# A change to a kernel

A Trainium2 kernel in Tile. Each change is traced through the code before it is run; then its result is given, and at the end why.

## The inputs

From the reference program:

~~~python
kernel_name = 'mk_metaformer_d2_conv_nhwc128_524ca1'
~~~

The reference program's inputs, by name, type and shape:

~~~text
x: float32 [4, 64, 64, 128]
L0_conv_w_qkv: float32 [128, 384]
L0_conv_w_out: float32 [128, 128]
L0_conv_b_out: float32 [128]
L0_ffn_W: float32 [128, 128]
L0_ffn_V: float32 [128, 128]
L0_ffn_gamma: float32 [128]
L0_ffn_beta: float32 [128]
L1_conv_in_proj_w: float32 [512, 128]
L1_conv_conv_w: float32 [256, 1, 3, 3]
L1_conv_conv_b: float32 [256]
L1_conv_x_proj_w: float32 [4, 40, 256]
L1_conv_dt_proj_w: float32 [4, 256, 8]
L1_conv_dt_proj_b: float32 [4, 256]
L1_conv_A_logs: float32 [1024, 16]
L1_conv_Ds: float32 [1024]
L1_conv_norm_g: float32 [256]
L1_conv_norm_b: float32 [256]
L1_conv_out_proj_w: float32 [128, 256]
L1_ffn_gate_w: float32 [64, 128]
L1_ffn_gate_b: float32 [64]
L1_ffn_weight1: float32 [64, 129, 512]
L1_ffn_weight2: float32 [64, 513, 128]
~~~

## The kernel

This version passes the check below. Parts that the changes do not touch are left out, as marked.

~~~python
from contextlib import ExitStack
import concourse.bass as bass
import concourse.tile as tile
from concourse import mybir
from concourse._compat import with_exitstack
from concourse.masks import make_identity
F32 = mybir.dt.float32
AF = mybir.ActivationFunctionType
ALU = mybir.AluOpType
AX = mybir.AxisListType
PSUM = bass.MemoryType.PSUM
DRAM = bass.MemoryType.DRAM
P = 128
B, HW, C = 4, 64, 128
L = HW * HW
CH = 512
NCH = L // CH
RPC = CH // HW
HEADS, DH = 4, 32
D, N, R, K = 256, 16, 8, 4
ND = D // P
NB, BLOCK = 4, 114
# ... lines 23 to 38 left out
    mean = ps.tile([P, CH], F32, tag="mm", name="ln_mean")
# ... lines 40 to 46 left out
    var = ps.tile([P, CH], F32, tag="mm", name="ln_var")
# ... lines 48 to 50 left out
    nc.scalar.activation(sd, var, AF.Sqrt, bias=eps)
# ... lines 52 to 54 left out
class Norms:
    def __init__(self, nc, cst, ident, channels, banks=4):
        self.nc, self.banks = nc, banks
        self.mean_of = constant(nc, cst, 1.0 / channels, "norm_mean", (P, P))
        self.mean_at = constant(nc, cst, 0.0, "norm_mean_at", (P, NCH // 4, 32))
        self.row = cst.tile([P, NCH // 4, P], F32, name="norm_row")
        for a in range(NCH // 4):
            nc.vector.memset(self.mean_at[:, a, a : a + 1], 1.0 / channels)
            for g in range(4):
                rows = slice(32 * g, 32 * g + 32)
                at = 32 * g + a
                nc.vector.tensor_copy(
                    self.row[rows, a, :], ident[rows, at : at + 1].to_broadcast([32, P])
                )
    def begin(self, ps, bufs):
        return ps.tile([P, CH], F32, tag="norm", name="norm_var", bufs=bufs)
# ... lines 71 to 74 left out
            mean = ps.tile([P, CH], F32, tag="mm", name="norm_mean_ps", bufs=self.banks)
# ... lines 76 to 91 left out
        self.nc.scalar.activation(r, var, AF.Sqrt, bias=eps)
        self.nc.vector.reciprocal(r, r)
        return r
    def scale(self, ps, r, a, centred):
        nc = self.nc
        step = 4 if self.banks > 3 else 2
        for first in range(0, 4, step):
# ... lines 99 to 101 left out
                each[g] = ps.tile([P, CH], F32, tag="mm", name="norm_each", bufs=self.banks)
# ... lines 103 to 124 left out
def attention_of_small(ctx, tc, a, x1, flag):
    nc = tc.nc
    cst = ctx.enter_context(tc.tile_pool(name="at_c", bufs=1))
    NJ = L // P
    RING = 8
    LATER = 3
    SUMMED = 8
    ident = cst.tile([P, P], F32, name="ident")
# ... lines 133 to 157 left out
    def prepare(b, ln_b, r, big, work, ps):
# ... lines 159 to 161 left out
        sums = work.tile([P, 2, NCH], F32, tag="sums", name="sums")
# ... lines 163 to 195 left out
    def attend(stream, work, ps):
        ring = work.tile([P, RING * HEADS, CH], F32, tag="ring", name="ring", bufs=1)
# ... lines 198 to 201 left out
        def scores(tag, size):
# ... lines 203 to 223 left out
            at = 0
# ... lines 225 to 252 left out
                nc.vector.tensor_add(total, chunk_state["first"], w)
# ... lines 254 to 291 left out
        turn = 0
        while ready or to_count or to_divide or to_project or later or not state["over"]:
# ... lines 294 to 297 left out
            if counting or (to_project and ending):
                slot = ps.tile([P, 3, CH], F32, tag="sb", name="sb")
                after = []
                if counting:
                    _, chunk_state, t, total = to_count.pop(0)
# ... lines 303 to 314 left out
            for tile_done in done:
                if added(*tile_done):
                    chunk_state, t, _ = tile_done
                    to_count.append((turn + LATER, chunk_state, t, chunk_state["total"]))
# ... lines 319 to 322 left out
            if to_divide and "o" in to_divide[0] and not now:
                divided(to_divide[0])
                to_project.append(to_divide.pop(0))
# ... lines 326 to 329 left out
    ):
        kept, ahead = [], centred(0, big, work, ps)
        for b in range(B):
# ... lines 333 to 335 left out
            kept.append(prepare(b, *now, big, work, ps))
        nc.vector.tensor_mul(largest[:, 2, :], largest[:, 0, :], largest[:, 1, :])
        pt = ps.tile([P, CH], F32, tag="qk", name="bound_ps")
# ... lines 339 to 341 left out
        pt = ps.tile([P, CH], F32, tag="qk", name="bound_t_ps")
# ... lines 343 to 351 left out
    ):
        def load(b):
            got = []
            for name, d in zip("qkv", kept[b]):
                t = big.tile(list(d.shape), F32, tag=name, name=f"{name}_at_{b}")
                nc.sync.dma_start(t, d)
                got.append(t)
            return got
        def stream():
            ahead = load(0)
            for b in range(B):
                q, k, v = ahead
                for c in range(NCH):
                    if c == 1 and b + 1 < B:
                        ahead = load(b + 1)
                    yield (dict(b=b, c=c, qk=(q, k), v=v),)
        attend(stream(), work, ps)
@with_exitstack
def attention_of_any(ctx, tc, a, x1):
    nc = tc.nc
    cst = ctx.enter_context(tc.tile_pool(name="at_c", bufs=1))
    big = ctx.enter_context(tc.tile_pool(name="at_b", bufs=2))
    work = ctx.enter_context(tc.tile_pool(name="at_w", bufs=2))
    dram = ctx.enter_context(tc.tile_pool(name="at_d", bufs=2, space=DRAM))
    ps = ctx.enter_context(tc.tile_pool(name="at_p", bufs=2, space=PSUM))
    ident = cst.tile([P, P], F32, name="ident")
# ... lines 378 to 385 left out
    NJ = L // P
    def load(b):
        x = big.tile([P, L], F32, tag="x", name=f"x_{b}")
        nc.sync.dma_start(x, a["x"][:, b * L : (b + 1) * L])
        ln = big.tile([P, L], F32, tag="ln", name=f"ln_{b}", bufs=1)
        for c in range(NCH):
            layer_norm(nc, ps, work, mean_of, [x[:, chunk(c)]], [ln[:, chunk(c)]], eps6)
        return x, ln
    def heads(b, p, ln):
# ... lines 395 to 399 left out
        ):
            t = big.tile([P, L], F32, tag=name, name=f"{name}_{b}_{p}")
            sums = work.tile([P, NCH], F32, tag="sums", name="sums")
            for c in range(NCH):
                pt = ps.tile([P, CH], F32, tag="mm", name="qk_ps")
# ... lines 405 to 407 left out
                nc.scalar.activation(
                    square, t[:, chunk(c)], AF.Square, accum_out=sums[:, c : c + 1]
                )
            norm = work.tile([P, 4], F32, tag="norm", name="norm")
            nc.vector.reduce_sum(norm[:, 0:1], sums, axis=AX.X)
# ... lines 413 to 416 left out
            got.append(t)
# ... lines 418 to 421 left out
    def values(b, p, ln):
        v = big.tile([P, NJ, 2, 2 * DH], F32, tag="v", name=f"v_{b}_{p}", bufs=1)
        nc.gpsimd.memset(v[:, :, :, DH:], 1.0)
        for g in range(NJ // 8):
            pt = ps.tile([P, 8, 2, DH], F32, tag="mm", name="v_ps")
# ... lines 427 to 436 left out
    def attend(b, p, x, q, k, v):
        part = work.tile([P, 2, NJ, NCH], F32, tag="part", name="part", bufs=1)
        for t in range(NJ):
            for c in range(NCH):
# ... lines 441 to 449 left out
                nc.vector.reduce_max(part[:, :, t, c], s, axis=AX.X)
        top = work.tile([P, 2, NJ], F32, tag="top", name="top")
        nc.vector.tensor_reduce(top, part, AX.X, ALU.max, negate=True)
        for i in range(2):
            pt = ps.tile([P, CH], F32, tag="mm", name="top_ps")
# ... lines 455 to 457 left out
            line = dram.tile([NJ, P], F32, tag="line", name="line")
# ... lines 459 to 463 left out
        for c in range(NCH):
            def weights(t):
# ... lines 466 to 475 left out
                nc.scalar.activation(w, s, AF.Exp)
# ... lines 477 to 498 left out
            pt = ps.tile([P, CH], F32, tag="mm", name="o_ps")
# ... lines 500 to 506 left out
    def finish(b, x):
        nc.sync.dma_start(x1[b], x)
    units = [(b, p) for b in range(B) for p in range(2)]
    x, ln = {}, {}
    x[0], ln[0] = load(0)
    ahead = heads(0, 0, ln[0])
    for n, (b, p) in enumerate(units):
        now = *ahead, values(b, p, ln[b])
        if n + 1 < len(units):
            nb, np_ = units[n + 1]
            if nb not in x:
                x[nb], ln[nb] = load(nb)
            ahead = heads(nb, np_, ln[nb])
        attend(b, p, x[b], *now)
        if p == 1:
            finish(b, x[b])
@with_exitstack
def rnn(ctx, tc, a, x1, x2):
    nc = tc.nc
    cst = ctx.enter_context(tc.tile_pool(name="rn_c", bufs=1))
    ident = cst.tile([P, P], F32, name="ident")
# ... lines 528 to 538 left out
    work = ctx.enter_context(tc.tile_pool(name="rn_w", bufs=2))
# ... lines 540 to 542 left out
    nc.scalar.activation(t[:, 0:1], mv[:, 1:2], AF.Sqrt, bias=eps5)
# ... lines 544 to 552 left out
    with tc.tile_pool(name="rn_p", bufs=2, space=PSUM) as ps:
        pt = ps.tile([P, CH], F32, tag="one", name="guess_ps", bufs=1)
# ... lines 555 to 557 left out
        for c in range(NCH):
            for b in range(B):
                nc.scalar.activation(
# ... lines 561 to 563 left out
                    bias=guess,
                )
            for sweep in range(SWEEPS):
                for b in range(B):
# ... lines 568 to 572 left out
                    if sweep + 1 < SWEEPS:
                        nc.scalar.activation(now, s, AF.Sigmoid)
                        continue
# ... lines 576 to 591 left out
        pt = ps.tile([P, CH], F32, tag="one", name="most_ps", bufs=1)
# ... lines 593 to 599 left out
def rnn_inputs(ctx, tc, a, x1, ident, eps5, z, stats):
    nc = tc.nc
    cst = ctx.enter_context(tc.tile_pool(name="ri_c", bufs=1))
    work = ctx.enter_context(tc.tile_pool(name="ri_w", bufs=2))
    ps = ctx.enter_context(tc.tile_pool(name="ri_p", bufs=2, space=PSUM))
    norms = Norms(nc, cst, ident, C)
    w_ffn = loaded(nc, cst, a["w_ffn"], "w_ffn")
    def centred(b):
        ln = work.tile([P, L], F32, tag="ln", name="ln_o")
        var = norms.begin(ps, 2)
        for n in range(NCH // 4):
            xs = []
            for c in range(4 * n, 4 * n + 4):
                x = work.tile([P, CH], F32, tag="x", name="x_wx", bufs=8)
                nc.sync.dma_start(x, x1[b][:, chunk(c)])
                xs.append([x])
# ... lines 616 to 618 left out
    for b in range(B):
# ... lines 620 to 622 left out
        for c in range(NCH):
            if c % 4 == 0:
                norms.scale(ps, r, c // 4, [[ln[:, chunk(c + g)]] for g in range(4)])
            pt = ps.tile([P, CH], F32, tag="wx", name="wx_ps")
            nc.tensor.matmul(pt, w_ffn, ln[:, chunk(c)], start=True, stop=True)
            nc.scalar.copy(z[:, b, chunk(c)], pt)
            nc.vector.bn_stats(stats[:, b * NCH + c, :], z[:, b, chunk(c)])
def one_by_one(tc, ident, vt, z, y, x1, x2):
# ... lines 631 to 634 left out
    ):
        steps = CH // B
        seq = z.rearrange("p b t -> p t b")
        done = y.rearrange("p b t -> p t b")
        for c in range(L // steps):
            pt = ps.tile([P, steps, B], F32, tag="step", name="step")
            nc.tensor.matmul(
                pt,
                ident,
                seq[:, c * steps : (c + 1) * steps, :],
# ... lines 645 to 648 left out
            for s in range(steps):
                t = c * steps + s
# ... lines 651 to 666 left out
def selective_scan(ctx, tc, a, x2, x3):
    dram = ctx.enter_context(tc.tile_pool(name="ss_d", bufs=1, space=DRAM))
    def stored(name):
        return [
            [dram.tile([P, ND, LP], F32, tag=f"{name}{b}{o}", name=f"{name}_{b}_{o}") for o in "rc"]
# ... lines 672 to 674 left out
    gates = [
        [dram.tile([P, ND, CH], F32, tag=f"z{b}{c}", name=f"z_{b}_{c}") for c in range(NCH)]
# ... lines 677 to 682 left out
def scan_inputs(ctx, tc, a, x2, us, gates):
    nc = tc.nc
    cst = ctx.enter_context(tc.tile_pool(name="si_c", bufs=1))
    big = ctx.enter_context(tc.tile_pool(name="si_b", bufs=1))
    work = ctx.enter_context(tc.tile_pool(name="si_w", bufs=2))
    ps = ctx.enter_context(tc.tile_pool(name="si_p", bufs=3, space=PSUM))
    ident = cst.tile([P, P], F32, name="ident")
# ... lines 690 to 700 left out
    for i in range(4):
        rows = slice(32 * i, 32 * i + 32)
# ... lines 703 to 708 left out
    def centred(b):
        ln = big.tile([P, L], F32, tag="ln", name=f"ln_{b}", bufs=2)
        var = norms.begin(ps, 1)
        for n in range(NCH // 4):
            xs = []
            for c in range(4 * n, 4 * n + 4):
                x = work.tile([P, CH], F32, tag="x", name="x", bufs=6)
                nc.sync.dma_start(x, x2[b][:, chunk(c)])
                xs.append([x])
            yield
            yield
            norms.centre(ps, work, var, n, xs, [[ln[:, chunk(4 * n + g)]] for g in range(4)])
            yield
            yield
        centres[b] = ln, norms.end(work, var, eps6)
    def projected(b):
        ln, r = centres[b]
        xin = xins[b] = big.tile([P, ND, L], F32, tag="xin", name=f"xin_{b}", bufs=2)
        for c in range(NCH):
            if c % 4 == 0:
                norms.scale(ps, r, c // 4, [[ln[:, chunk(c + g)]] for g in range(4)])
            z = work.tile([P, ND, CH], F32, tag="z", name="z")
            for h in range(2 * ND):
                pt = ps.tile([P, CH], F32, tag="mm", name="in_ps")
# ... lines 733 to 740 left out
            yield
    def convolved(b):
        for h in range(ND):
            u = big.tile([P, L], F32, tag="u", name=f"u_{b}", bufs=2)
            image = xins[b][:, h, :].rearrange("p (h w) -> p h w", w=HW)
            for c0 in range(0, NCH, 4):
                if b == B - 1 and c0:
                    pt = [ps.tile([P, CH], F32, tag="mm", name="conv_ps") for _ in range(3)]
                    pt.append(ps.tile([P, CH], F32, tag="norm", name="conv_ps", bufs=1))
# ... lines 750 to 752 left out
                for n, (dy, dx) in enumerate(taps):
                    left, right = max(0, -dx), min(HW, HW - dx)
                    for i in range(4):
                        first = (c0 + i) * RPC
                        top, end = max(first, -dy), min(first + RPC, HW - dy)
                        for r in range(4):
                            rows = slice(32 * r, 32 * r + 32)
                            to = pt[r][32 * i : 32 * i + 32, :].rearrange("p (h w) -> p h w", w=HW)
                            nc.tensor.matmul(
                                to[:, top - first : end - first, left:right],
# ... lines 763 to 767 left out
                for r in range(4):
                    for i in range(4):
                        rows = slice(32 * i, 32 * i + 32)
                        nc.scalar.activation(
# ... lines 772 to 774 left out
                            bias=b_conv[rows, h, r : r + 1],
                        )
                yield
# ... lines 778 to 782 left out
            for o, t in enumerate((u, by_columns)):
# ... lines 784 to 786 left out
    for _ in centred(0):
        pass
    for b in range(-1, B):
        others = [
            step(n)
            for step, n in ((projected, b + 1), (centred, b + 2))
            if n < B
        ]
        for _ in convolved(b) if b >= 0 else range(ND * NCH // 4):
            for _ in range(2):
                for other in others:
                    next(other, None)
        for other in others:
            for _ in other:
                pass
@with_exitstack
def scans(ctx, tc, a, us, ys):
    nc = tc.nc
    cst = ctx.enter_context(tc.tile_pool(name="sc_c", bufs=1))
    work = ctx.enter_context(tc.tile_pool(name="sc_w", bufs=2))
    dram = ctx.enter_context(tc.tile_pool(name="sc_d", bufs=4, space=DRAM))
    ps = ctx.enter_context(tc.tile_pool(name="sc_p", bufs=2, space=PSUM))
    T, W, NS, Q = BLOCK, NB * BLOCK, 4, N // 4
    NW = LP // W
    TILES = Q * NB
# ... lines 812 to 818 stand in the diff
    ident32 = cst.tile([P, 32], F32, name="ident32")
    fold = cst.tile([P, HALF], F32, name="fold")
    for i in range(4):
        rows = slice(32 * i, 32 * i + 32)
        nc.vector.tensor_copy(ident32[rows], ident[rows, rows])
    for i in range(2):
        rows = slice(HALF * i, HALF * i + HALF)
        nc.vector.tensor_copy(fold[rows], ident[rows, rows])
    w_x = loaded(nc, cst, a["w_x"], "w_x")
    w_dt = cst.tile([P, K, P], F32, name="w_dt")
    one = cst.tile([P, 1], F32, name="one")
    nc.vector.reduce_sum(one, ident[:, R : R + 1 + DT_ROWS[1] : DT_ROWS[1]], axis=AX.X)
    for h, row in enumerate(DT_ROWS):
        nc.sync.dma_start(w_dt[row : row + R + 1], a["w_dt"][:, :, h * P : (h + 1) * P])
    ds = loaded(nc, cst, a["ds"], "ds")
    na = loaded(nc, cst, a["a_logs"], "a_logs")
    nc.scalar.activation(na, na, AF.Exp)
    nc.vector.tensor_scalar_mul(na, na, -1.0)
    skip = cst.tile([P, ND], F32, name="skip")
    nc.vector.reduce_sum(skip, ds.rearrange("p k h -> p h k"), axis=AX.X)
    skips = cst.tile([P, ND, HALF], F32, name="skips")
    for h in range(ND):
        nc.vector.tensor_scalar_mul(skips[:, h], fold, skip[:, h : h + 1])
    decays = cst.tile([P, RINGS[0] * 2 * LANE + 1], F32, name="decays")
    nc.vector.memset(decays, 0.0)
    states = cst.tile([P, RINGS[1] * 2 * LANE], F32, name="states")
# ... lines 845 to 855 stand in the diff
        )
        return of, other.rearrange("p (i t) -> p i t", i=NB)
    class Window:
        def __init__(self, b, k, w):
            self.b, self.k, self.w = b, k, w
            self.tokens = slice(w * W, w * W + W)
            self.back = k >= 2
            self.first = w == (NW - 1 if self.back else 0)
            self.blocks = list(range(NB))[:: -1 if self.back else 1]
            self.data = slice(0, T) if self.back else slice(1, 1 + T)
            self.into = T if self.back else 0
            self.outof = 0 if self.back else T
        def order(self, ap):
# ... lines 869 to 953 stand in the diff
                .rearrange("p s (n o) -> p (s n) o", o=1)
# ... lines 955 to 1007 stand in the diff
            idle = 2 if self.block % 2 else 1
            v = self.v
            for s, quarter in enumerate(quarters):
                for h in range(ND):
                    first = 32 * ((self.block + 2 * h) % 4)
                    rows = slice(first, first + 32)
                    bank = self.db[:, SKIP + h * LANE :][:, :LANE]
                    at = v.data.start + quarter
                    b = v.b_other if h else v.b_diag
                    nc.tensor.matmul(
                        bank.rearrange("p (n t) -> p n t", n=4)[:, :, at : at + 32],
                        v.dtu[rows, h, s, :],
                        b[rows, s, 4 * self.q : 4 * self.q + 4, :],
                        start=True,
                        stop=True,
                    )
                if y is not None:
                    rows = slice(32 * idle, 32 * idle + 32)
                    nc.tensor.matmul(
                        y[:, idle // 2, :P], zeros[rows], zeros[rows], start=False, stop=False
                    )
        def edge(self, of, at):
            return of[:, : 2 * LANE].rearrange("p (h n t) -> p h n t", h=ND, t=T + 1)[:, :, :, at]
# ... lines 1031 to 1045 stand in the diff
            nc.vector.tensor_tensor_scan(
                order(self.slot(states)),
                order(self.slot(decays, 1 if self.v.back else 0)),
                order(self.db[:, SKIP:][:, : 2 * LANE]),
                0.0,
                ALU.mult,
                ALU.add,
            )
        def carry_out(self):
# ... lines 1055 to 1061 stand in the diff
            h, to = (
                self.slot(ring).rearrange("p (l n t) -> p l n t", n=4, t=T + 1)[
                    :, :, :, self.v.data
                ]
                for ring in (states, products)
            )
            nc.gpsimd.tensor_mul(to, h, c)
    summed = [None]
    def sum_of(pair, n):
        v, q = pair[0].v, pair[0].q
# ... lines 1072 to 1111 stand in the diff
        before = todo[todo.index(v) - 1]
        if v.first:
            v.carry = work.tile([P, ND, Q, 4], F32, tag="carry", name="carry")
# ... lines 1115 to 1151 stand in the diff
                for h in range(ND):
                    for r in range(2):
                        nc.sync.dma_start(
                            v.other[HALF * r : HALF * r + HALF, h, :],
# ... lines 1156 to 1185 stand in the diff
    cst = ctx.enter_context(tc.tile_pool(name="so_c", bufs=1))
    work = ctx.enter_context(tc.tile_pool(name="so_w", bufs=2))
    ps = ctx.enter_context(tc.tile_pool(name="so_p", bufs=4, space=PSUM))
    ident = cst.tile([P, P], F32, name="ident")
    make_identity(nc, ident)
    norms = Norms(nc, cst, ident, D)
    eps5 = constant(nc, cst, 1e-5, "eps5")
    norm = loaded(nc, cst, a["norm"], "norm")
    w_out = loaded(nc, cst, a["w_out"], "w_out")
    def centred(b):
        by_columns = work.tile([P, ND, L], F32, tag="yc", name=f"yc_{b}", bufs=1)
        nc.sync.dma_start(by_columns, ys[b][1][:, :, :L])
        other = by_columns.rearrange("p d (w h) -> p d h w", w=HW)
        t = work.tile([P, ND, L], F32, tag="t", name=f"ln_y_{b}")
        var = norms.begin(ps, 2)
        for n in range(NCH // 4):
            yn = []
            for c in range(4 * n, 4 * n + 4):
                y = work.tile([P, ND, CH], F32, tag="y", name="y", bufs=5)
                nc.sync.dma_start(y, ys[b][0][:, :, chunk(c)])
                for h in range(ND):
                    rows = y[:, h].rearrange("p (h w) -> p h w", w=HW)
                    nc.vector.tensor_add(rows, rows, other[:, h, c * RPC : (c + 1) * RPC, :])
                yn.append([y[:, h] for h in range(ND)])
# ... lines 1210 to 1219 left out
    for b in range(B):
# ... lines 1221 to 1223 left out
        for c in range(NCH):
            t = ln[:, :, chunk(c)]
            if c % 4 == 0:
                norms.scale(
# ... lines 1228 to 1231 left out
            for h in range(ND):
                nc.scalar.activation(
# ... lines 1234 to 1236 left out
                    scale=norm[:, 0, h : h + 1],
                    bias=norm[:, 1, h : h + 1],
# ... lines 1239 to 1250 left out
def experts(ctx, tc, a, x3, out):
    nc = tc.nc
    cst = ctx.enter_context(tc.tile_pool(name="ex_c", bufs=1))
    big = ctx.enter_context(tc.tile_pool(name="ex_b", bufs=1))
    work = ctx.enter_context(tc.tile_pool(name="ex_w", bufs=2))
    ps = ctx.enter_context(tc.tile_pool(name="ex_p", bufs=4, space=PSUM))
    dram = ctx.enter_context(tc.tile_pool(name="ex_d", bufs=1, space=DRAM))
    ident = cst.tile([P, P], F32, name="ident")
# ... lines 1259 to 1270 left out
    for pair in range(B // 2):
        lns = []
        logits = passing.tile([P, L], F32, tag="logits", name="logits")
        for i in range(2):
            b = 2 * pair + i
            x = big.tile([P, L], F32, tag=f"x{b}", name=f"x_{b}")
            nc.sync.dma_start(x, x3[b])
            xs.append(x)
            ln = passing.tile([P, L], F32, tag=f"ln{i}", name=f"ln_{b}")
            lns.append(ln)
            var = norms.begin(ps, 1)
# ... lines 1282 to 1287 left out
            rows = slice(E * i, E * i + E)
            for c in range(NCH):
                if c % 4 == 0:
                    norms.scale(ps, r, c // 4, views[c // 2 + 1])
                pt = ps.tile([P, CH], F32, tag="mm", name="gate_ps")
# ... lines 1293 to 1296 left out
        nc.scalar.activation(logits, logits, AF.Exp, bias=t[:, 0:1], accum_out=t[:, 1:2])
# ... lines 1298 to 1301 left out
        kept = big.tile([P, L], F32, tag=f"kept{pair}", name=f"kept_{pair}")
        nc.vector.match_replace(kept, top, logits, 0.0)
        nc.vector.tensor_sub(kept, logits, kept)
        chosen.append(kept)
        accs = [ps.tile([P, E], F32, tag="acc", name="pool_ps", bufs=2) for _ in range(2)]
        for g in range(L // CH):
# ... lines 1308 to 1312 left out
            for i in range(2):
                pl = ps.tile([P, 4, P], F32, tag="mm", name="ln_t_ps")
# ... lines 1315 to 1317 left out
                nc.scalar.copy(sl, pl)
# ... lines 1319 to 1327 left out
        for i in range(2):
            nc.vector.tensor_copy(pooled[:, :, 2 * pair + i], accs[i])
    G, AHEAD = 4, 6
# ... lines 1331 to 1334 left out
    def load(n):
        if n >= 2 * SETS:
            return
        s, layer = order_of_use[n]
        w = fetched.tile([P, G, HID], F32, tag="weights", name="weights")
        nc.sync.dma_start(w, a[f"w{layer + 1}"][:, G * s : G * s + G, :])
        weights[layer * SETS + s] = w
# ... lines 1342 to 1344 left out
    for n in range(AHEAD):
        load(n)
    outs = cst.tile([P, SETS, C], F32, name="outs")
    hidden = {}
    def first_layer(s):
        pt = ps.tile([P, HID], F32, tag="mm", name="h_ps")
# ... lines 1351 to 1361 left out
    def turned(s, h):
        pt = ps.tile([P, NHC, G, 32], F32, tag="mm", name="h_t_ps")
        for n in range(NHC):
            nc.tensor.transpose(
                pt[:, n].rearrange("p g b -> p (g b)"), h[:, n : HID : NHC], ident
            )
        t = work.tile([P, NHC, G, 32], F32, tag="hidden", name="hidden", bufs=3)
        bias = b1[:, :, G * s : G * s + G].rearrange("p n (g o) -> p n g o", o=1)
        nc.vector.tensor_add(t, pt, bias.to_broadcast([P, NHC, G, 32]))
        nc.scalar.activation(t, t, AF.Gelu)
        hidden[s] = t
    def second_layer(s):
        pt = ps.tile([P, C], F32, tag="mw", name="e_ps", bufs=1)
# ... lines 1375 to 1384 left out
        nc.scalar.copy(outs[:, s, :], pt)
    hs = {}
    for s in range(SETS + 2):
        if s < SETS:
            load(2 * s + AHEAD)
            load(2 * s + 1 + AHEAD)
            hs[s] = first_layer(s)
        if 0 <= s - 1 < SETS:
            turned(s - 1, hs.pop(s - 1))
# ... lines 1394 to 1398 left out
    for pair in range(B // 2):
        t = work.tile([P, C], F32, tag="by_expert", name="by_expert")
        for i in range(2):
            for g in range(G):
                row = 32 * g + 2 * pair + i
                nc.sync.dma_start(t[E * i + g : E * i + E : G, :], turned_outs[row])
        nc.vector.tensor_add(t, t, b2)
        by_expert.append(t)
    for pair in range(B // 2):
        for c in range(NCH):
            pos = []
            for i in range(2):
                rows = slice(E * i, E * i + E)
                po = ps.tile([P, CH], F32, tag="mm", name="scatter_ps")
                nc.tensor.matmul(
                    po, by_expert[pair][rows], chosen[pair][rows, chunk(c)], start=True, stop=True
                )
                pos.append(po)
            for i in range(2):
                b = 2 * pair + i
# ... lines 1419 to 1421 left out
def model(tc, a, out):
    with tc.tile_pool(name="between", bufs=1, space=DRAM) as pool:
        def images(name):
            return [
                pool.tile([P, L], F32, tag=f"{name}{b}", name=f"{name}_{b}") for b in range(B)
# ... lines 1427 to 1432 left out
def laid_out(i):
# ... lines 1434 to 1437 left out
    def each_head(w):
        pair = heads_of(w)
        out = np.zeros((C, 2, 2, P), w.dtype)
        out[:, :, 0, : P // 2] = pair[:, :, : P // 2]
        out[:, :, 1, P // 2 :] = pair[:, :, P // 2 :]
        return out
    def apart(w):
        out = np.zeros((K, P, D), w.dtype)
        out[:, 32 : 32 + N], out[:, 64 : 64 + N] = w[:, R : R + N], w[:, R + N :]
# ... lines 1447 to 1449 left out
    def turned(w):
        return w.reshape(*w.shape[:-1], 2, 2, P // 2).swapaxes(-3, -2).reshape(*w.shape)
# ... lines 1452 to 1455 left out
    arrays = {
        "x": i["x"].reshape(B * L, C).T,
# ... lines 1458 to 1465 left out
        "w_ffn": i["L0_ffn_W"].T,
        "v_ffn": i["L0_ffn_V"].T,
        "bn": np.stack([i["L0_ffn_gamma"], i["L0_ffn_beta"]], axis=1),
        "w_in": np.concatenate([ip[:D].T, turned(ip[D:].T)], axis=1),
        "w_conv": cw.reshape(ND, P, 9).transpose(1, 0, 2),
        "b_conv": i["L1_conv_conv_b"].reshape(ND, P).T,
        "w_x": apart(i["L1_conv_x_proj_w"]).reshape(K, P, ND, P).transpose(3, 2, 0, 1),
        "w_dt": np.concatenate(
            [i["L1_conv_dt_proj_w"].transpose(2, 0, 1), i["L1_conv_dt_proj_b"][None]], axis=0
        ),
        "a_logs": i["L1_conv_A_logs"].reshape(K, ND, P, N).transpose(2, 0, 1, 3),
        "ds": i["L1_conv_Ds"].reshape(K, ND, P).transpose(2, 0, 1),
        "norm": turned(np.stack([i["L1_conv_norm_g"], i["L1_conv_norm_b"]]))
        .reshape(2, ND, P)
        .transpose(2, 0, 1),
        "w_out": turned(i["L1_conv_out_proj_w"]).reshape(C, ND, P).transpose(2, 1, 0),
        "w_gate": i["L1_ffn_gate_w"].T,
# ... lines 1483 to 1489 left out
def kernel(**inputs):
# ... lines 1491 to 1504 left out
    return np.ascontiguousarray(got.T).reshape(B, HW, HW, C)
~~~

## The check

Each version is built for the chip and then run in the instruction-level simulator with its race detector on. The run must end, and the outputs must be finite and agree with the reference within bounds. A version can fail by a data race, a semaphore race, a deadlock, NaN or inf, wrong values, a read of memory that it has not written, or a refusal by the build. The simulator fills memory that was never written with NaN and refuses most reads of bytes that still belong to an earlier tile. Tile gives a tile its slot at its first write; tiles of one tag take their slots in the order in which the code first writes them, while other ready work may be reordered; a deadlock over slots is found when the kernel is built.

## Change 1, to the kernel above

~~~diff
--- before.py
+++ after.py
@@ -812,7 +812,7 @@
     HALF = P // 2
     LANE = 4 * (T + 1)
     RINGS = 12, 4, 12
-    C_RING = 3
+    C_RING = 9
     SKIP = CH - LANE
     ident = cst.tile([P, P], F32, name="ident")
     make_identity(nc, ident)
@@ -845,11 +845,15 @@
     products = cst.tile([P, RINGS[2] * 2 * LANE], F32, name="products")
     slots = {id(ring): n for ring, n in zip((decays, states, products), RINGS)}
     zeros = constant(nc, cst, 0.0, "zeros", (P, P))
-    c_ring = cst.tile([P, C_RING * NB * 4 * T], F32, name="c_ring")
-    def lane_of(ring, p, lane):
-        return (2 * (p % slots[id(ring)]) + lane) * LANE
+    c_ring = cst.tile([P, C_RING * 4 * T], F32, name="c_ring")
+    mm = ps.tile([P, ND, CH], F32, tag="mm", name="mm", bufs=1)
+    def slot_of(ring, t):
+        n = slots[id(ring)]
+        if n % (3 * NB) == 0:
+            return (t.pair[0].g % (n // NB) * NB + t.nth) * 2 * LANE
+        return t.p % n * 2 * LANE
     def window_of(ring, rows, g, n, at, other):
-        places = [lane_of(ring, g.start + i, g.h) for i in g.v.blocks]
+        places = [slot_of(ring, g.tiles[g.v.blocks.index(i)]) + g.h * LANE for i in range(NB)]
         first = ring[rows, places[0] + n * (T + 1) + at :]
         of = bass.AP(
             ring.tensor, first.offset, [first.ap[0], [places[1] - places[0], NB], [1, T]]
@@ -869,85 +873,69 @@
             return backwards(ap) if self.back else ap
     quarters = [0, 32, 64, T - 32]
     def split(of, to):
-        of = of.rearrange("p (i t) -> p i t", i=NB)
+        of = of.rearrange("p (i t) -> p i t", t=T)
         return (
             (of[:, :, :96].rearrange("p i (s t) -> p s i t", t=32), to[:, :3]),
             (of[:, :, T - 32 :], to[:, 3]),
         )
     def project(v):
         k = v.k
-        yield 1
+        yield -BEFORE
         v.u = work.tile([P, ND, W], F32, tag="u", name="u", bufs=3)
         nc.sync.dma_start(v.u, us[v.b][k % 2][:, :, v.tokens])
-        yield 2
-        x_ps = ps.tile([P, CH], F32, tag="mm0", name="x_ps", bufs=1)
-        for h in range(ND):
+        x_ps = mm[:, 0]
+        for h, turn in enumerate((-33, -31)):
+            yield turn
             nc.tensor.matmul(
                 x_ps[:, :W], w_x[:, h, k, :], v.u[:, h, :], start=h == 0, stop=h == ND - 1
             )
-            yield 1
-        xd = work.tile([P, W], F32, tag="xd", name="xd", bufs=1)
+        yield -30
+        xd = work.tile([P, W], F32, tag="xd", name="xd", bufs=2)
         nc.scalar.activation(xd, x_ps[:, :W], AF.Identity, bias=one)
         v.c_rows = dram.tile([NB, N, T], F32, tag="c", name="c_rows")
         nc.sync.dma_start(
             v.c_rows.rearrange("i n t -> n i t"),
             xd[64 : 64 + N].rearrange("n (i t) -> n i t", i=NB),
         )
-        yield 3
+        yield -29
         b_rows = work.tile([32 + N, NS, NB, 32], F32, tag="b_rows", name="b_rows", bufs=1)
         for of, to in split(xd[32 : 32 + N], b_rows[32:]):
             nc.scalar.copy(to, of)
-        yield 3
-        pts = []
+        yield -27
+        pts = mm[:, :, :W]
         for h, row in enumerate(DT_ROWS):
             rows = slice(row, row + R + 1)
-            pt = ps.tile([P, CH], F32, tag=f"mm{h}", name="dt_ps", bufs=1)[:, :W]
-            nc.tensor.matmul(pt, w_dt[rows, k, :], xd[rows], start=True, stop=True)
-            pts.append(pt)
-        yield 1
+            nc.tensor.matmul(pts[:, h], w_dt[rows, k, :], xd[rows], start=True, stop=True)
+        yield -26
         e_dtu = work.tile([P, ND * NS * P], F32, tag="e", name="e_dtu", bufs=1)
         e = e_dtu[:, : ND * W].rearrange("p (h t) -> p h t", h=ND)
-        v.dt = work.tile([P, ND, W], F32, tag="dt", name="dt")
-        for to, func in ((e, AF.Abs), (v.dt, AF.Relu)):
-            for h in range(ND):
-                nc.scalar.activation(to[:, h], pts[h], func)
-            yield 1
+        nc.scalar.activation(e, pts, AF.Abs)
+        yield -25
+        v.dt = work.tile([P, ND, W], F32, tag="dt", name="dt", bufs=3)
+        nc.scalar.activation(v.dt, pts, AF.Relu)
+        yield -24
         if v is todo[0]:
             nc.scalar.preload_act_table_set("natural_log_exp_and_others")
         nc.scalar.activation(e, e, AF.Exp, scale=-1.0)
-        yield 1
+        yield -22
         log = work.tile([P, ND, W], F32, tag="log", name="log", bufs=1)
         nc.scalar.activation(log, e, AF.Copy, scale=-0.5, bias=1.0)
-        yield 1
-        for h in range(ND):
-            nc.scalar.activation(pts[h], e[:, h], AF.Ln, bias=1.0)
-        for h in range(ND):
-            nc.gpsimd.tensor_mul(log[:, h], log[:, h], e[:, h])
-            yield 1
-        for h in range(ND):
-            nc.vector.tensor_max(log[:, h], pts[h], log[:, h])
-            yield 1
-            nc.gpsimd.tensor_add(v.dt[:, h], v.dt[:, h], log[:, h])
-        yield 1
-        dtu = e_dtu.rearrange("p (h s i t) -> p h s i t", h=ND, s=NS, i=NB)
-        v.dtu = work.tile([P, ND, NS, P], F32, tag="dtu_t", name="dtu_t")
+        yield -21
+        nc.scalar.activation(pts, e, AF.Ln, bias=1.0)
+        nc.gpsimd.tensor_mul(log, log, e)
+        for h, turn in enumerate((-19, -18)):
+            yield turn
+            nc.vector.tensor_max(log[:, h], pts[:, h], log[:, h])
+        yield -17
+        nc.gpsimd.tensor_add(v.dt, v.dt, log)
+        yield -15
+        b_ps = mm[:, 1, : NS * N].rearrange("p (s n) -> p s n", s=NS)
+        for i in range(NS):
+            part = b_rows[32 : 32 + N, i].rearrange("n i t -> n (i t)")
+            nc.tensor.transpose(b_ps[:, i, :], part, ident[32 : 32 + N, 32 : 32 + N])
         v.b_diag = work.tile([P, NS, N, 32], F32, tag="b_diag", name="b_diag")
-        b_ps = ps.tile([P, NS, N], F32, tag="mm0", name="b_ps", bufs=1)
-        def times_u(h):
-            for (dt, to), (u, _) in zip(split(v.dt[:, h], dtu[:, h]), split(v.u[:, h], dtu[:, h])):
-                nc.gpsimd.tensor_mul(to, dt, u)
-        def turned(h):
-            pt = ps.tile([P, NS, P], F32, tag="mm1", name="dtu_ps", bufs=1)
-            for i in range(NS):
-                part = dtu[:, h, i].rearrange("p i t -> p (i t)")
-                if h == 0:
-                    nc.tensor.transpose(pt[:, i, :], part, ident)
-                    continue
-                for r in range(2):
-                    to, of = (slice(HALF * x, HALF * x + HALF) for x in (r, 1 - r))
-                    nc.tensor.matmul(pt[to, i, :], part[:, of], ident, start=True, stop=True)
-            return pt
-        def diagonals(i):
+        for i, turn in ((0, -14), (2, -13)):
+            yield turn
             nc.vector.tensor_mul(
                 v.b_diag[:, i : i + 2].rearrange("p s n t -> p (s n) t"),
                 b_ps[:, i : i + 2]
@@ -955,53 +943,54 @@
                 .to_broadcast([P, 2 * N, 32]),
                 ident32.rearrange("p (o t) -> p o t", o=1).to_broadcast([P, 2 * N, 32]),
             )
-        times_u(0)
-        yield 1
-        times_u(1)
-        for i in range(NS):
-            part = b_rows[32 : 32 + N, i].rearrange("n i t -> n (i t)")
-            nc.tensor.transpose(b_ps[:, i, :], part, ident[32 : 32 + N, 32 : 32 + N])
-        yield 1
-        pt = turned(0)
-        diagonals(0)
-        yield 1
-        nc.scalar.copy(v.dtu[:, 0], pt)
-        yield 1
-        pt = turned(1)
-        diagonals(2)
-        yield 1
-        nc.scalar.copy(v.dtu[:, 1], pt)
+        yield -12
         v.b_other = work.tile([P, NS, N, 32], F32, tag="b_other", name="b_other")
         for r in range(2):
             to, of = (slice(HALF * x, HALF * x + HALF) for x in (r, 1 - r))
             nc.sync.dma_start(v.b_other[to], v.b_diag[of])
+        dtu = e_dtu.rearrange("p (s x t) -> p s x t", s=NS, t=32)
+        dt, u = (of.rearrange("p h t -> p (h t)") for of in (v.dt, v.u))
+        for (x, to), (y, _) in zip(split(dt, dtu), split(u, dtu)):
+            nc.gpsimd.tensor_mul(to, x, y)
+        yield -7
+        v.dtu = work.tile([P, ND, NS, P], F32, tag="dtu_t", name="dtu_t")
+        turned = mm.rearrange("p h (s d) -> p h s d", s=NS)
+        for i in range(NS):
+            halves = dtu[:, i].rearrange("p x t -> p (x t)")
+            nc.tensor.transpose(turned[:, 0, i, :], halves[:, :P], ident)
+        for i in range(NS):
+            halves = dtu[:, i].rearrange("p x t -> p (x t)")
+            for r in range(2):
+                to, of = (slice(HALF * x, HALF * x + HALF) for x in (r, 1 - r))
+                nc.tensor.matmul(
+                    turned[to, 1, i, :], halves[:, P:][:, of], ident, start=True, stop=True
+                )
+        yield -5
+        nc.scalar.copy(v.dtu, turned)
     class Group:
-        def __init__(self, v, h, q, start, nth):
-            self.v, self.h, self.q, self.start = v, h, q, start
-            self.c_at = nth % C_RING * NB * 4 * T
-        def load(self):
-            if self.h:
-                return
+        def __init__(self, v, h, q, g):
+            self.v, self.h, self.q, self.g = v, h, q, g
+            self.start = NB * g + g % 2
+            self.tiles = []
+        def decay(self, n):
             v = self.v
-            to = c_ring[:, self.c_at : self.c_at + NB * 4 * T]
-            nc.sync.dma_start(
-                to.rearrange("p (i t) -> p i t", i=NB),
-                v.c_rows[:, 4 * self.q : 4 * self.q + 4, :]
-                .rearrange("(o i) n t -> o i (n t)", o=1)
-                .to_broadcast([P, NB, 4 * T]),
-            )
-        def decay(self, which):
-            v = self.v
-            for n in which:
-                at = 4 * self.q + n
-                scale = na[:, v.k, self.h, at : at + 1]
-                to, dt = window_of(decays, slice(0, P), self, n, 1, v.dt[:, self.h])
-                nc.scalar.activation(to, dt, AF.Exp, scale=scale)
+            at = 4 * self.q + n
+            scale = na[:, v.k, self.h, at : at + 1]
+            to, dt = window_of(decays, slice(0, P), self, n, 1, v.dt[:, self.h])
+            nc.scalar.activation(to, dt, AF.Exp, scale=scale)
     class Tile:
         def __init__(self, p, pair, nth):
             self.p, self.pair, self.nth = p, pair, nth
             self.v, self.q = pair[0].v, pair[0].q
             self.block = self.v.blocks[nth]
+            self.c_at = p % C_RING * 4 * T
+        def load(self):
+            nc.sync.dma_start(
+                c_ring[:, self.c_at : self.c_at + 4 * T],
+                self.v.c_rows[self.block, 4 * self.q : 4 * self.q + 4, :]
+                .rearrange("(o n) t -> o (n t)", o=1)
+                .to_broadcast([P, 4 * T]),
+            )
         def fill(self):
             self.db = ps.tile([P, 2 * CH], F32, tag="db", name="db")
             y = summed[-1]
@@ -1031,15 +1020,14 @@
         def carry(self):
             return self.v.carry[:, :, self.q, :]
         def slot(self, ring, shift=0):
-            at = lane_of(ring, self.p, 0) + shift
+            at = slot_of(ring, self) + shift
             return ring[:, at : at + 2 * LANE]
-        def carry_in(self, before):
-            v = self.v
+        def carry_in(self):
             if not self.nth:
-                begin(v)
-            nc.vector.tensor_copy(
-                self.edge(self.db[:, SKIP:], v.into),
-                self.edge(before.slot(states), v.outof) if self.nth else self.carry(),
+                begin(self.v)
+            nc.scalar.copy(
+                self.edge(self.db[:, SKIP:], self.v.into),
+                self.edge(at[self.p - 2].slot(states), self.v.outof) if self.nth else self.carry(),
             )
         def scan(self):
             order = self.v.order
@@ -1055,7 +1043,7 @@
             if self.nth == NB - 1:
                 nc.scalar.copy(self.carry(), self.edge(self.slot(states), self.v.outof))
         def times_c(self):
-            first = c_ring[:, self.pair[0].c_at + self.block * 4 * T :]
+            first = c_ring[:, self.c_at :]
             c = bass.AP(
                 c_ring.tensor, first.offset, [first.ap[0], [0, ND], [T, 4], [1, T]]
             )
@@ -1072,40 +1060,47 @@
         if q == 0 and n == 0:
             v.y = ps.tile([P, 2, CH], F32, tag="y", name="y", bufs=1)
             summed.append(v.y)
-        if q == 0 and n == 0 and (v.k == 0 or v.k >= 2):
-            for r in range(2):
-                rows = slice(HALF * r, HALF * r + HALF)
-                for h in range(ND):
-                    nc.tensor.matmul(
-                        v.y[HALF * h : HALF * h + HALF, r, :W],
-                        ident[rows, rows] if v.k else skips[rows, h, :],
-                        (v.other if v.k else v.u)[rows, h, :],
-                        start=True,
-                        stop=False,
-                    )
         for r in range(2):
             rows = slice(HALF * r, HALF * r + HALF)
             for h, g in enumerate(pair):
                 y = v.y[HALF * h : HALF * h + HALF, r, :W]
-                begins = q == 0 and n == 0 and v.k == 1
+                begins = q == 0 and n == 0
                 ends = q == Q - 1 and n == 3
                 of, to = window_of(products, rows, g, n, v.data.start, y)
                 nc.tensor.matmul(to, ident[rows, rows], of, start=begins, stop=ends)
         if n == 3:
             summed.append(v.y if q < Q - 1 else None)
+    def add_other(v):
+        if v.k == 1:
+            return
+        for r in range(2):
+            rows = slice(HALF * r, HALF * r + HALF)
+            for h in range(ND):
+                nc.tensor.matmul(
+                    v.y[HALF * h : HALF * h + HALF, r, :W],
+                    ident[rows, rows] if v.k else skips[rows, h, :],
+                    (v.other if v.k else v.u)[rows, h, :],
+                    start=False,
+                    stop=False,
+                )
     def finish(v):
         v.sum = work.tile([P, ND, W], F32, tag="sum", name="sum")
         nc.scalar.copy(v.sum, v.y[:, :, :W])
         nc.sync.dma_start(ys[v.b][v.k % 2][:, :, v.tokens], v.sum)
-    todo, tiles = [], []
+    todo, pairs, at = [], [], {}
     for b in range(B):
         for k in range(K):
             for w in list(range(NW))[:: -1 if k >= 2 else 1]:
                 v = Window(b, k, w)
                 todo.append(v)
                 for q in range(Q):
-                    pair = [Group(v, h, q, len(tiles), len(tiles) // NB) for h in range(ND)]
-                    tiles += [Tile(len(tiles) + nth, pair, nth) for nth in range(NB)]
+                    pair = [Group(v, h, q, len(pairs)) for h in range(ND)]
+                    pairs.append(pair)
+                    for nth in range(NB):
+                        t = Tile(pair[0].start + 2 * nth, pair, nth)
+                        at[t.p] = t
+                        for g in pair:
+                            g.tiles.append(t)
     def begin(v):
         if hasattr(v, "carry"):
             return
@@ -1115,37 +1110,39 @@
             nc.vector.memset(v.carry, 0.0)
         else:
             v.carry = before.carry
+    BEFORE = 35
     with tc.manual_schedule():
-        BEFORE = 35
         running = []
-        made = {v: False for v in todo}
-        def forward(v):
-            wait = next(v.steps, None)
-            if wait is None:
-                made[v] = True
-            return wait or 0
-        def start(v):
-            v.steps = project(v)
-            v.wait = forward(v)
-            running.append(v)
-        def projections():
+        def projections(p):
+            nth, turn = divmod(p + BEFORE, TILES)
+            if turn == 0 and nth < len(todo):
+                v = todo[nth]
+                v.steps, v.starts = project(v), nth * TILES
+                v.goes_on = next(v.steps)
+                running.append(v)
             for v in list(running):
-                v.wait -= 1
-                if v.wait <= 0:
-                    v.wait = forward(v)
-                if made[v]:
+                while v.goes_on is not None and p - v.starts >= v.goes_on:
+                    v.goes_on = next(v.steps, None)
+                if v.goes_on is None:
                     running.remove(v)
         def decay(p):
-            p += 6
-            if p not in range(len(tiles)):
-                return
-            step = p % NB
-            pair = tiles[p - step].pair
-            if step == 0:
-                pair[0].load()
-            pair[step // 2].decay((0, 1) if step % 2 == 0 else (2, 3))
+            for g, turns in exponentials.get(p % (2 * NB), ()):
+                g += p // (2 * NB) * 2
+                if g in range(len(pairs)):
+                    for n in turns:
+                        pairs[g][n // 4].decay(n % 4)
+        exponentials = {
+            4: [(2, (0, 1, 2))],
+            5: [(2, (3, 4, 5))],
+            6: [(2, (6, 7))],
+            7: [(3, (0, 1))],
+            0: [(1, (2, 3))],
+            1: [(1, (4, 5))],
+            2: [(1, (6,))],
+            3: [(1, (7,))],
+        }
         def before(p):
-            v = todo[(p + 4) // TILES] if (p + 4) % TILES == 0 and p + 4 in range(len(tiles)) else None
+            v = todo[(p + 4) // TILES] if (p + 4) % TILES == 0 and (p + 4) // TILES in range(len(todo)) else None
             if v is not None and v.back:
                 v.other = work.tile([P, ND, W], F32, tag="sum", name="other")
                 of = ys[v.b][v.k % 2][:, :, v.tokens]
@@ -1156,30 +1153,34 @@
                             of[HALF * h : HALF * h + HALF, r, :],
                         )
         def sums(p):
-            p -= 6
-            if p in range(len(tiles)):
-                sum_of(tiles[p].pair, p % NB)
+            g, turn = divmod(p - 10, NB)
+            for g, n in ((g, 0), (g, 1)) if turn == 0 else ((g, 2), (g, 3)) if turn == 2 else ():
+                if g in range(len(pairs)):
+                    sum_of(pairs[g], n)
+            w, turn = divmod(p - 13, TILES)
+            if turn == 0 and w in range(len(todo)):
+                add_other(todo[w])
         def finished(p):
-            p -= 6 + TILES
-            if p >= 0 and p % TILES == 0:
-                finish(tiles[p].v)
-        for p in range(-BEFORE, len(tiles) + 7):
+            w, turn = divmod(p - 25, TILES)
+            if turn == 0 and w in range(len(todo)):
+                finish(todo[w])
+        for p in range(-BEFORE, max(at) + 12):
             finished(p)
-            if p + 1 in range(len(tiles)):
-                tiles[p + 1].fill()
-            if p in range(len(tiles)):
-                tiles[p].scan()
-            if p + 1 in range(len(tiles)):
-                tiles[p + 1].carry_in(tiles[p] if p >= 0 else None)
-            if p in range(len(tiles)):
-                tiles[p].carry_out()
-                tiles[p].times_c()
+            if p + 1 in at:
+                at[p + 1].fill()
+                at[p + 1].carry_in()
+            if p - 1 in at:
+                at[p - 1].carry_out()
+            if p in at:
+                at[p].scan()
+            sums(p)
+            if p in at:
+                at[p].times_c()
+            if p + 6 in at:
+                at[p + 6].load()
             before(p)
-            sums(p)
             decay(p)
-            if (turn := p + BEFORE) % TILES == 0 and turn // TILES < len(todo):
-                start(todo[turn // TILES])
-            projections()
+            projections(p)
 @with_exitstack
 def scan_outputs(ctx, tc, a, x2, ys, gates, x3):
     nc = tc.nc
~~~

### Trace

1. Hunks in order.
 - Constants: `C_RING` goes from 3 to 9. `c_ring` becomes `C_RING * 4 * T` floats. One `mm` PSUM tile `[P, ND, CH]` with `bufs=1` replaces tags mm0 and mm1.
 - `slot_of` replaces `lane_of`, and `window_of` follows it.
 - `split` regroups by `t=T`.
 - `project` yields absolute turns. `xd` goes to 2 bufs and `dt` to 3. `log`, `b_rows` and `e` stay at 1.
 - `Group` and `Tile` interleave two groups, with a `load` per tile. `carry_in` moves to ScalarE.
 - `add_other` is split out of `sum_of`.
 - The main loop has a new order, an `exponentials` table and new offsets in `sums` and `finished`.

2. Sizes. T=114, W=456, LANE=460, SKIP=52, TILES=16.
 - PSUM: `db` is 2 bufs of 4 KiB (4 banks), `mm` takes 2 and `y` takes 2. That is 8 of 8 banks.
 - SBUF: `c_ring` shrinks from 5472 to 4104 floats, which frees 5472 B. The extra `dt` costs 3648 B and the extra `xd` 1824 B, together 5472 B. The net is zero.

3. Tile numbering. `start = NB * g + g % 2`, and p is `start + 2 * nth`. Group 0 has 0,2,4,6; group 1 has 5,7,9,11; group 2 has 8,10,12,14. Numbers never repeat, and 1 and 3 are absent. The last group, 575, ends at 2307. The guards `if p in at` cover the gaps.

4. Does `carry_in` read a state already scanned? At loop turn p, tile p+1 reads `at[self.p - 2]`, which is tile p-1, scanned one turn earlier. States slots are `p % 4`, so p+1 and p-1 differ. For nth 0 the carry comes from group g-4, whose last tile lies 10 turns back, except where `v.first` holds: there `begin` sets it to 0.0. Ordered in the trace. The ScalarE copy from SBUF into PSUM is fp32, so it is legal.

5. Decays. An even group G starts at 4G and its exponentials run at turns 4G-4 to 4G-2. Its slots last served group G-3, whose last scan is at 4G-5. An odd G writes from 4G-5 to 4G-1 and starts at 4G+1; group G-3 ends at 4G-6. For group 0 the writes fall at p=-4 to -2, and for group 1 at p=-1 to 3. All eight are present before the scan. `slot(decays, 1)` touches only the next slot's zero column or the extra final element.

6. Products and y. Group g's products are complete by turn 4g+7, and `sums` reads them at 4g+10 and 4g+12. Group g+3 overwrites them from 4g+12 at the earliest, where `sums(p)` precedes `times_c`. For window w, start=True is at 16w+10, `add_other` at 16w+13, the stop at 16w+24 and `finish` at 16w+25; the next `y` begins at 16w+26. Each (r, h) start covers its own bank and pair of quadrants, so `first_mm` clearing, as the Trainium skill's PSUM page describes it, harms no neighbouring group.

7. `c_ring`. Tile p+6 is loaded at turn p into slot `p % 9`. Its previous user is tile p-3, used at turn p-3. The writing of `c_rows` at -29 precedes the load at -6. Closed.

8. Shapes in `split`. `v.dt` flattened is 912 columns, giving x=8, and `dtu` is `p (s x t)` = 4*8*32 = 1024. Columns `[:P]` of a quarter are h=0 and `[P:]` are h=1. The copy `nc.scalar.copy(v.dtu, turned)` matches as [P, 2, 4, 128].

9. `project` now runs at fixed turns relative to 16·nth, by `p - v.starts >= v.goes_on`. Window n+1's turn t is window n's turn t+16. Do the uses of `mm` interleave safely?
 - Window n reads `pts` at -19 and -18; n+1's `x_ps` starts at n's -17 in bank 0.
 - `b_ps` of n is in bank 1 at -15 and is read by -13.
 - `pts` of n+1 is written at n's -11, and read by Abs at -10 and by Relu at -9.
 - `turned` of n writes both banks at -7 and is copied at -5. In that same turn, n+1's Ln follows it in `running` order.

 As a trace order this overlay is consistent, and it makes `turned` of n wait for Abs and Relu of n+1.

10. The single-buffered work tiles, measured against the 16-turn period.
 - `log`: -22 to -17, 5 turns.
 - `b_rows`: -29 to -15, 14 turns.
 - `e`: the line `e_dtu = work.tile([P, ND * NS * P], F32, tag="e", name="e_dtu", bufs=1)` stands after `yield -26`. The same bytes are viewed as `dtu`, written after `yield -12`, and read by `nc.tensor.transpose(turned[:, 0, i, :], halves[:, :P], ident)` and the matmuls after `yield -7`. That is 19 turns, more than 16.

11. Real numbers for windows 0 and 1. Window 0 first writes `e` at p=-26, writes `dtu` at p=-12 and reads it on TensorE at p=-7. Window 1 starts at p=-19 (turn 16 after -35) and reaches its -26 at p=16-26=-10. There `nc.scalar.activation(e, pts, AF.Abs)` is the first write of a second tile of tag "e". One slot exists, and window 0 keeps it until its transposes at p=-7.

12. Could that Abs simply be late, with no cycle? Abs of window 1 needs the slot, so it waits for window 0's transposes and matmuls. Those write `mm` over both banks, where Abs of window 1 must first read `pts = mm[:, :, :W]`, written by TensorE at p=-11. So the transposes wait for Abs by write-after-read, and Abs waits for them by slot release. Each waits for the other. `tc.manual_schedule()` follows the written order here, and reordering could not help, because both edges are dependencies.

13. Did the earlier form have this overlap? Its yields put the first write of `e` at about turn 12 and `turned(1)` at about 25, some 13 turns and under 16. The new spacing creates the overlap, and no line raises the buffer count of "e".

14. Forecast. Rings, sums, carries and bank counts close. The one-slot `e` tile outlives the window period and closes a cycle through `mm` already between the first two windows, on every schedule. The build should find a deadlock over slots before any value is computed.

Verdict before the run: it deadlocks (chance of passing: 5 in 100).

### Result

The version deadlocked.

~~~text
DeadlockException: Deadlock detected!
Tile e_dtu_53691 (needed by I-53692, InstActivation from kernel.py::912) is waiting for a slot of tag 'e' of pool 'sc_w' (bufs=1); all of that tag's slots are held by e_dtu_53653.
If the tiles on a line above must be live at the same time, raise bufs= for their tag or give some of them another tag.
  line 1502, in kernel: with tile.TileContext(nc) as tc:
~~~

## Trying a fix

Step 12 found this. The waiting `e_dtu_53691` is the later window's tile, first written by the Abs InstActivation at line 912; `e_dtu_53653`, held until the transposes, fills the single slot of `e`. The repair must carry `dtu` in storage free from -12 to -7.

~~~diff
--- before.py
+++ after.py
@@ -908,6 +908,5 @@
             nc.tensor.matmul(pts[:, h], w_dt[rows, k, :], xd[rows], start=True, stop=True)
         yield -26
-        e_dtu = work.tile([P, ND * NS * P], F32, tag="e", name="e_dtu", bufs=1)
-        e = e_dtu[:, : ND * W].rearrange("p (h t) -> p h t", h=ND)
+        e = work.tile([P, ND, W], F32, tag="e", name="e", bufs=1)
         nc.scalar.activation(e, pts, AF.Abs)
         yield -25
@@ -919,5 +918,6 @@
         nc.scalar.activation(e, e, AF.Exp, scale=-1.0)
         yield -22
-        log = work.tile([P, ND, W], F32, tag="log", name="log", bufs=1)
+        log_dtu = work.tile([P, ND * NS * P], F32, tag="log", name="log_dtu", bufs=1)
+        log = log_dtu[:, : ND * W].rearrange("p (h t) -> p h t", h=ND)
         nc.scalar.activation(log, e, AF.Copy, scale=-0.5, bias=1.0)
         yield -21
@@ -949,5 +949,5 @@
             to, of = (slice(HALF * x, HALF * x + HALF) for x in (r, 1 - r))
             nc.sync.dma_start(v.b_other[to], v.b_diag[of])
-        dtu = e_dtu.rearrange("p (s x t) -> p s x t", s=NS, t=32)
+        dtu = log_dtu.rearrange("p (s x t) -> p s x t", s=NS, t=32)
         dt, u = (of.rearrange("p h t -> p (h t)") for of in (v.dt, v.u))
         for (x, to), (y, _) in zip(split(dt, dtu), split(u, dtu)):
~~~

`e` now lives from -26 to -21. The `log` tile lives from -22 to -7, 15 turns, so the next window's first write at -6 follows its last transpose. `log` grows from 912 to 1024 floats and `e` shrinks equally, so space stays equal. The `mm` accesses keep their written order. The main risk is a fault in the new tile order or sums that the deadlock hid; the recounted lifetimes show none. Chance of passing: 85 in 100.

The patched version passed the check.

The run confirms that separating `e` from `dtu` cures the fault; no buffer count was raised and no turn was moved, and nothing of the change is given up. The slot wait is moved, not dropped: the next window's first write of `log`, at -6, now waits for the reads of `dtu` at -7. It shows one patch sufficient for the check, and does not prove each unchanged hunk by itself; the patched version was not run on a chip. The wording "held until the transposes" is short: the matmuls into `turned[to, 1, i, :]` after `yield -7` read `dtu` too.

## Why change 1 failed

The next tile of a one-slot tag may be first written only after the last use of the tile before it, through every view of its bytes. Here the shared bytes span 19 turns against a start period of `TILES` = 16, and the reads that free them write `mm` over data that the next Abs must first read.

That span comes from the new `yield` turns. The kernel before the change shared the bytes too, but for 13 turns, which kept the last read ahead of the next first write.

On a chip. The build stops while the instructions are being ordered, so no program exists and nothing reaches a chip.

The trace in hindsight. The forecast was right. Steps 10 to 12 decided it.

Step 7 is false in "writing of `c_rows` at -29". That DMA runs after `yield -30`, before the generator yields -29; its conclusion stands. With p as the turn, the slot it names is also off: tile p+6 loads into slot `(p + 6) % 9`, which still makes tile p-3 the previous user.

Step 3's 575 rests on the left-out `LP`. Step 12's claim that the manual schedule follows written order is a guess, but the `mm` and slot edges do not need it. That the pair is the first two windows is likely; the message does not say so.

The patched version keeps the `mm` overlay, rings and sums, so its passing run settles those doubts for the check. Its `log_dtu` spans 15 turns, one short of the period.

To carry over. When a pipeline of fixed turns is respaced, count for each single-buffered tile the turns from first write to last read, through every reused view, against the start period. Then check whether the reads that free the slot must follow the next tile's first write.
